# Attention block loop on the tensor engine: score look-ahead, the order of score, max-tile and product matmuls, and the step of the row-max transposes

A Trainium2 kernel in raw Bass, reviewed for correctness before it was run.

## The reference

~~~python
import numpy as np
import jax
import jax.numpy as jnp
def _softmax(x, axis=-1):
    return jax.nn.softmax(x, axis=axis)
def _gelu(x):
    return jax.nn.gelu(x, approximate=True)
def _silu(x):
    return jax.nn.silu(x)
def _sigmoid(x):
    return jax.nn.sigmoid(x)
def _layernorm(x, axis=-1, eps=1e-05):
    m = jnp.mean(x, axis=axis, keepdims=True)
    v = jnp.var(x, axis=axis, keepdims=True)
    return (x - m) / jnp.sqrt(v + eps)
def _scatter_add(tgt, idx, src, axis=0):
    return tgt.at[idx].add(src)
def _segment_sum(src, seg, n):
    return jax.ops.segment_sum(src, seg, n)
kernel_name = 'mk_seq_preln_d1_jaxref_r8_f2b9a6'
def setup_inputs(seed: int=0):
    np.random.seed(seed)
    _w = jnp.asarray
    def _L0_attn_setup():
        import jax, jax.numpy as jnp
        import numpy as np
        D_MODEL = 256
        N_HEADS = 16
        N_KV = 4
        GROUP = N_HEADS // N_KV
        D_K = D_MODEL // N_HEADS
        D_V = D_MODEL // N_KV
        THETA = 10000.0
        Q_DIM = N_HEADS * D_K
        K_DIM = N_KV * D_K
        V_DIM = N_KV * D_V
        def _apply_rope(t, sin, cos):
            half = t.shape[-1] // 2
            x1, x2 = (t[..., :half], t[..., half:])
            rot = jnp.concatenate([-x2, x1], axis=-1)
            return t * cos + rot * sin
        key = jax.random.key(seed)
        k1, k2, k3 = jax.random.split(key, 3)
        x = jax.random.normal(k1, (2, 256, D_MODEL), dtype=jnp.float32)
        W_attn = jax.random.normal(k2, (D_MODEL, Q_DIM + K_DIM + V_DIM), dtype=jnp.float32) * 0.02
        W_out = jax.random.normal(k3, (N_HEADS * D_V, D_MODEL), dtype=jnp.float32) * 0.02
        b_out = jnp.zeros((D_MODEL,), dtype=jnp.float32)
        return {'x': x, 'W_attn': W_attn, 'W_out': W_out, 'b_out': b_out}
    _L0_attn_in = _L0_attn_setup()
    def _L0_ffn_setup():
        import jax, jax.numpy as jnp
        import numpy as np
        EPS = 1e-08
        def _quantize(w):
            gamma = jnp.mean(jnp.abs(w))
            return jnp.clip(jnp.round(w / (gamma + EPS)), -1.0, 1.0)
        def _bitlinear(x, w):
            return jnp.matmul(x, _quantize(w).T)
        key = jax.random.key(seed)
        k1, k2, k3, k4 = jax.random.split(key, 4)
        d, h = (256, 704)
        x = jax.random.normal(k1, (4, 256, d), dtype=jnp.float32)
        w1 = jax.random.normal(k2, (h, d), dtype=jnp.float32)
        w2 = jax.random.normal(k3, (h, d), dtype=jnp.float32)
        w3 = jax.random.normal(k4, (d, h), dtype=jnp.float32)
        return {'x': x, 'w1': w1, 'w2': w2, 'w3': w3}
    _L0_ffn_in = _L0_ffn_setup()
    _d = {'L0_attn_x': _L0_attn_in['x'], 'L0_attn_W_attn': _L0_attn_in['W_attn'], 'L0_attn_W_out': _L0_attn_in['W_out'], 'L0_attn_b_out': _L0_attn_in['b_out'], 'L0_ffn_w1': _L0_ffn_in['w1'], 'L0_ffn_w2': _L0_ffn_in['w2'], 'L0_ffn_w3': _L0_ffn_in['w3']}
    _x0 = _d['L0_attn_x']
    _d['L0_attn_x'] = jax.random.normal(jax.random.fold_in(jax.random.key(seed), 1), (1, 2048, 256), dtype=_x0.dtype)
    del _x0
    return _d
def reference(L0_attn_x, L0_attn_W_attn, L0_attn_W_out, L0_attn_b_out, L0_ffn_w1, L0_ffn_w2, L0_ffn_w3):
    def _L0_attn_ref(x, W_attn, W_out, b_out):
        import jax, jax.numpy as jnp
        import numpy as np
        D_MODEL = 256
        N_HEADS = 16
        N_KV = 4
        GROUP = N_HEADS // N_KV
        D_K = D_MODEL // N_HEADS
        D_V = D_MODEL // N_KV
        THETA = 10000.0
        Q_DIM = N_HEADS * D_K
        K_DIM = N_KV * D_K
        V_DIM = N_KV * D_V
        def _apply_rope(t, sin, cos):
            half = t.shape[-1] // 2
            x1, x2 = (t[..., :half], t[..., half:])
            rot = jnp.concatenate([-x2, x1], axis=-1)
            return t * cos + rot * sin
        B, L, _ = x.shape
        qkv = x @ W_attn
        q = qkv[..., :Q_DIM].reshape(B, L, N_HEADS, D_K).transpose(0, 2, 1, 3)
        k = qkv[..., Q_DIM:Q_DIM + K_DIM].reshape(B, L, N_KV, D_K).transpose(0, 2, 1, 3)
        v = qkv[..., Q_DIM + K_DIM:].reshape(B, L, N_KV, D_V).transpose(0, 2, 1, 3)
        inv_freq = 1.0 / THETA ** (jnp.arange(0, D_K, 2, dtype=jnp.float32) / D_K)
        freqs = jnp.arange(L, dtype=jnp.float32)[:, None] * inv_freq[None, :]
        ang = jnp.concatenate([freqs, freqs], axis=-1)
        sin, cos = (jnp.sin(ang), jnp.cos(ang))
        q = _apply_rope(q.astype(jnp.float32), sin, cos).astype(x.dtype)
        k = _apply_rope(k.astype(jnp.float32), sin, cos).astype(x.dtype)
        qg = q.reshape(B, N_KV, GROUP, L, D_K)
        scores = jnp.einsum('bkgqd,bkld->bkgql', qg, k) / D_K ** 0.5
        probs = jax.nn.softmax(scores, axis=-1)
        ctx = jnp.einsum('bkgql,bkle->bkgqe', probs, v)
        ctx = ctx.reshape(B, N_HEADS, L, D_V).transpose(0, 2, 1, 3).reshape(B, L, N_HEADS * D_V)
        return ctx @ W_out + b_out
    def _L0_ffn_ref(x, w1, w2, w3):
        import jax, jax.numpy as jnp
        import numpy as np
        EPS = 1e-08
        def _quantize(w):
            gamma = jnp.mean(jnp.abs(w))
            return jnp.clip(jnp.round(w / (gamma + EPS)), -1.0, 1.0)
        def _bitlinear(x, w):
            return jnp.matmul(x, _quantize(w).T)
        x1 = _bitlinear(x, w1)
        x2 = _bitlinear(x, w2)
        hidden = jax.nn.sigmoid(x1) * x2
        return _bitlinear(hidden, w3)
    x = L0_attn_x
    x = x + _L0_attn_ref(_layernorm(x, axis=-1), L0_attn_W_attn, L0_attn_W_out, L0_attn_b_out)
    x = x + _L0_ffn_ref(_layernorm(x, axis=-1), L0_ffn_w1, L0_ffn_w2, L0_ffn_w3)
    return x
_drawn_inputs = setup_inputs
def setup_inputs(seed=0):
    import zlib
    import numpy as np
    out = dict(_drawn_inputs(seed))
    spreads = {'L0_attn_b_out': (0.0, 0.304)}
    factors = {'L0_attn_W_attn': 6.77, 'L0_attn_W_out': 7.555}
    for name, (base, spread) in spreads.items():
        noise = np.random.default_rng([zlib.crc32(name.encode()), seed]).standard_normal(out[name].shape)
        drawn = base * np.exp(spread * noise) if base else spread * noise
        out[name] = jnp.asarray(drawn.astype(out[name].dtype))
    for name, factor in factors.items():
        out[name] = (out[name] * factor).astype(out[name].dtype)
    return out
~~~

## The kernel before

This version passed the check below.

Parts that the change does not touch are left out, as marked.

~~~python
import concourse.bass as bass
from concourse import mybir
from contextlib import ExitStack
import numpy as np
fp32 = mybir.dt.float32
bf16 = mybir.dt.bfloat16
fp16 = mybir.dt.float16
u32 = mybir.dt.uint32
ALU = mybir.AluOpType
ACT = mybir.ActivationFunctionType
AX = mybir.AxisListType
L, D = 2048, 256
NH, NKV, DK, DV = 16, 4, 16, 64
HF = DK // 2
FF = 704
P = 128
NT = L // P
NC = L // 512
DC = D // P
NB = NH * NC
STEPS = NT // 2
KROWS = 6 * DK
MROW = KROWS
QROWS = KROWS + 4
SHIFT = 8.3125
VW = 130
POOLW = 736
FCH = [(i * P, min(P, FF - i * P)) for i in range((FF + P - 1) // P)]
OC = NH * DV // P
AHEAD = 14
LASTW = 512
ROUNDED = (3, 5)
NR = NC * 3
PSLOTS = 6
TERMS = [(0, 0), (0, 1), (1, 0), (1, 1), (0, 2), (2, 0)]
def layer(nc, x, w_qkv, w_out, b_out, w1t, w2t, w3t, cos_t, sin_t, ksin_t, ident, out):
    q_parts = nc.dram_tensor("q_parts", (3, NH, 2, HF, L), bf16, kind="Internal").ap()
    k_parts = nc.dram_tensor("k_parts", (3, NKV * DK, L), bf16, kind="Internal").ap()
    ctx = ExitStack()
    with ctx:
        def sb(name, shape, dt):
            return ctx.enter_context(nc.sbuf_tensor(name, shape, dt))
        def sem(name):
            return ctx.enter_context(nc.semaphore(name))
        QC = sb("QC", [P, NB, 512], bf16)
        KA = sb("KA", [P, NKV * L], bf16)
        VP = sb("VP", [P, NT, NKV, VW], fp16)
        PF = sb("PF", [P, 4, 1024], fp32)
        PR = sb("PR", [P, 4, 1024], fp16)
        PH = sb("PH", [P, 2, 1024], fp16)
        MX = sb("MX", [P, 4, 4], fp32)
        NM = sb("NM", [P, 4], fp32)
        R1 = sb("R1", [P, 4], fp32)
        MP = sb("MP", [P, 4, 4], bf16)
        EV = sb("EV", [P, 4, 129], fp32)
        CS = sb("CS", [P, 4, DV], fp32)
        RR = sb("RR", [P, 4], fp32)
        XS = sb("XS", [P, NT, D], fp32)
        WO = sb("WO", [P, 2, OC, D], fp16)
        WT = sb("WT", [P, 2 * DC * FF + len(FCH) * D], fp16)
# ... lines 61 to 63 left out
        PT = sb("PT", [P, PSLOTS, 3, 512], bf16)
        XNT = sb("XNT", [P, DC, L], fp32)
        ID = sb("ID", [P, P], fp32)
        IDB = sb("IDB", [P, P], bf16)
        IDH = sb("IDH", [P, P], fp16)
        ONES = sb("ONES", [P, P], fp32)
        BO = sb("BO", [P, D], fp32)
        ST = sb("ST", [P, NT, 6], fp32)
        MV = sb("MV", [P, NT, 2], fp32)
        RS = sb("RS", [P, 6, NT], fp32)
        WS = sb("WS", [P, 16], fp32)
        AM = sb("AM", [P, 2], fp32)
        YS = sb("YS", [P, 1], fp32)
        WC = sb("WC", [P, 8], fp32)
        SC = sb("SC", [P, 8], fp32)
        QCF = QC[:, :, :].rearrange("p b n -> p (b n)").bitcast(fp32)
        XN = PF[:, :, :].rearrange("p a b -> p (a b)").rearrange("p (t n) -> p t n", t=NT)
        VF = PF[:, :, :].rearrange("p a b -> p (a b)")
        COS = WO[:, :, :, :].rearrange("p w c n -> p (w c n)").bitcast(fp32)
        SIN = WT[:, 0:2 * L].bitcast(fp32)
        KSIN = QCF[:, 8192:10240]
        RT = QCF[:, 10240:15360].rearrange("p (s n) -> p s n", n=512)
        WQ = PR[:, :, :].rearrange("p a b -> p (a b)").bitcast(fp32)[:, 0:1280].rearrange("p (c n) -> p c n", c=DC)
        QF = QC[:, :, :].rearrange("p b n -> p (b n)").bitcast(fp16)\
            .rearrange("p (b w i e) -> p b w i e", b=NB, w=2, i=4)
        CT = KA[:, :].bitcast(fp16).rearrange("p (r i w c t) -> p r i w c t", r=2, i=2, w=2, c=OC)
        CTW = KA[:, :].bitcast(u32).rearrange("p (r i n) -> p r i n", r=2, i=2)
        WR = XNT[:, 1, :]
# ... lines 92 to 94 left out
        HP = QCF[:, 0:6144].bitcast(fp16).rearrange("p (r q f t) -> p r q f t", r=2, q=2, f=len(FCH))
        SG = QCF[:, 8192:9216].rearrange("p (r t) -> p r t", r=2)
        HD = QCF[:, 9216:11264].rearrange("p (r t) -> p r t", r=4)
        PHI = PF[:, :, :].rearrange("p a b -> p (a b)").bitcast(bf16)\
            .rearrange("p (a b two) -> p a b two", a=4, two=2)[:, :, :, 1]
        PTF = PT[:, :, :, :].rearrange("p a b c -> p (a b c)").bitcast(fp32)
        RW1, RW2, RW3 = PTF[:, 0:DC * FF], PTF[:, DC * FF:2 * DC * FF], \
            PTF[:, 2 * DC * FF:2 * DC * FF + len(FCH) * D]
        PS = ctx.enter_context(nc.psum_tensor("PS", [P, 8, 512], fp32))
        SCO = PS[:, 0:4, :]
        ACC = PS[:, 6:8, :].rearrange("p b (i n) -> p (b i) n", i=2)
        MT = PS[:, 4, :].bitcast(bf16)
# ... lines 107 to 117 left out
        (k_in, k_ones, amax_d, aall_p, vscale, v_hi, vp_ready) = map(sem, (
            "k_in", "k_ones", "amax_d", "aall_p", "vscale", "v_hi", "vp_ready"))
        (wabs, wsum, wgam, w_tern) = map(sem, ("wabs", "wsum", "wgam", "w_tern"))
        s_ready = sem("s_ready")
        e_done = sem("e_done")
        x_ready = sem("x_ready")
        x_read = sem("x_read")
        nm_d = sem("nm_d")
        mt_ready = sem("mt_ready")
        m_rows = sem("m_rows")
        r_pool = sem("r_pool")
        r_dve = sem("r_dve")
        p_round = sem("p_round")
        pv_done = sem("pv_done")
        evac = sem("evac")
        rr_d = sem("rr_d")
        cs_p = sem("cs_p")
# ... lines 135 to 144 left out
        def kv_of(b):
            return b // (NB // NKV)
        def max_tiles(s):
            return [(1 if s < 1 else 2, (2 * s + AHEAD) % 16 + n) for n in range(2)]
        def high_part(s):
            return PH[:, ROUNDED.index(s) % 2, :] if s in ROUNDED else PHI[:, s % 4, :]
        def exponentials(eng, b, s):
            if s in ROUNDED:
                eng.wait_ge(p_round, len(ROUNDED) * b + ROUNDED.index(s) + 1)
            else:
                eng.wait_ge(e_done, 8 * b + s + 1)
        def rotated(i):
            return (None, i, 64) if i < NC else ((i - NC) % 2, (i - NC) // 2, P)
        def q_bank(j, half):
            return (6, 0, 2, 0)[j] + half
        def sent(i):
            before = [16 * (1 if n < NC else 3) for n in range(i % PSLOTS, i + 1, PSLOTS)]
            return parts_out[i % PSLOTS], sum(before)
        def v_part(h, at):
# ... lines 164 to 166 left out
        def context_half(eng, copy, done, words, m, i, hp):
# ... lines 168 to 171 left out
            if words:
                copy(CTW[rows, m % 2, i, :], banks.rearrange("p b n -> p (b n)").bitcast(u32)).then_inc(done, 1)
            else:
                copy(CT[rows, m % 2, i, :, :, :].rearrange("p w c t -> p (w c t)"),
                     banks.rearrange("p b n -> p (b n)").bitcast(fp16)).then_inc(done, 1)
        @block.sync
        def _(sp):
# ... lines 179 to 190 left out
            def send(i):
# ... lines 192 to 194 left out
                if half is None:
                    sp.dma_start(k_parts[:, :, tok].rearrange("q r n -> r q n"), PT[0:64, i % PSLOTS, :, :]
                                 ).then_inc(parts_out[i % PSLOTS], 16)
                else:
                    for q in range(3):
                        sp.dma_start(q_parts[q, :, half, :, tok], PT[:, i % PSLOTS, q, :]
# ... lines 201 to 211 left out
            for j in range(NC):
                for i in range(NC + (2 * j + 1 if j else 0), min(NC + 2 * j + 3, NR)):
                    send(i)
                for i in (NC + 2 * j, NC + 2 * j + 1):
# ... lines 216 to 239 left out
        def _(pool):
# ... lines 241 to 269 left out
            pool.wait_ge(rw_zero, 1)
            def pool_block(b, first=False, width=POOLW):
                for s in range(STEPS):
                    t = 8 * b + s
                    exponentials(pool, b, s)
                    if not (first and s < 4):
                        pool.wait_ge(pv_done, t - 3)
                    nc.gpsimd.tensor_tensor(PR[:, s % 4, 0:width], PF[:, s % 4, 0:width], high_part(s)[:, 0:width],
                                            ALU.subtract).then_inc(r_pool, 1)
                    if s == 3 and not first:
                        add_parts(b - 1)
            def add_parts(b):
                pool.wait_ge(evac, b + 1)
                nc.gpsimd.tensor_tensor(CS[:, :, :], EV[:, :, 0:DV], EV[:, :, DV + 1:129], ALU.add).then_inc(cs_p, 1)
            pool_block(0, first=True)
            with pool.Fori(1, NB - 2) as b:
                pool_block(b)
# ... lines 287 to 296 left out
        def _(act):
# ... lines 298 to 334 left out
            def take_out(b):
                act.wait_ge(pv_done, 8 * b + 8)
                nc.scalar.copy(EV[:, :, :], ACC[:, :, 0:129]).then_inc(evac, 1)
            def max_rows(b):
                act.wait_ge(mt_ready, b + 1)
                nc.scalar.copy(QC[MROW:MROW + 4, bass.ds(b, 1), :].rearrange("p o n -> p (o n)"),
                               MT[MROW:MROW + 4, 0:512]).then_inc(m_rows, 1)
            def context_high(b):
                act.wait_ge(norm_d, b + 1)
# ... lines 344 to 346 left out
            def sum_abs(m):
                act.wait_ge(rw_in[m], 16 if m < 2 else 32)
                if m == 2:
                    act.wait_ge(rw_zero, 1)
                nc.scalar.activation(w_abs[m].rearrange("p c n -> p (c n)").bitcast(bf16), (RW1, RW2, RW3)[m],
                                     ACT.Abs, accum_out=WS[:, m:m + 1]).then_inc(wabs, 1)
            def act_block(b, first=False, ahead=2):
                for s in range(STEPS):
                    t = 8 * b + s
                    act.wait_ge(s_ready, t + 1)
                    if first and s in (0, 2):
                        act.wait_ge(vp_ready, 1 + s // 2)
                    if not (first and s < 4):
                        act.wait_ge(pv_done, t - 3)
                    nc.scalar.activation(PF[:, s % 4, :].rearrange("p (k n) -> p k n", k=2),
                                         SCO[:, 2 * (s % 2):2 * (s % 2) + 2, :], ACT.Exp).then_inc(e_done, 1)
                    if s in ROUNDED:
                        act.wait_ge(e_done, t + 1)
                        nc.scalar.copy(PH[:, ROUNDED.index(s) % 2, :], PF[:, s % 4, :]).then_inc(p_round, 1)
                    if s == 1 and not first:
                        take_out(b - 1)
                    if s == 6 and ahead >= 1:
                        max_rows(b + 1)
                    if s == 7 and not first:
                        context_high(b - 1)
                    if first and s in (3, 5, 7):
                        sum_abs((s - 3) // 2)
                    if s == 4 and ahead == 0:
                        act.wait_ge(wo_scale, 1)
                        nc.scalar.activation(WO[:, 0, :, :].rearrange("p c n -> p (c n)"), WR, ACT.Copy,
# ... lines 377 to 380 left out
            max_rows(0)
            act_block(0, first=True)
            with act.Fori(1, NB - 2) as b:
                act_block(b)
            act_block(NB - 2, ahead=1)
            act_block(NB - 1, ahead=0)
            take_out(NB - 1)
            def norm_high(j):
# ... lines 389 to 408 left out
            NG = NC * len(FCH)
# ... lines 410 to 422 left out
        def _(dve):
# ... lines 424 to 454 left out
            def rope(i):
# ... lines 456 to 463 left out
                if half is None:
# ... lines 465 to 467 left out
                    need(step(nc.vector.tensor_tensor(RT[0:64, p2, :], kp[64:128, :], KSIN[64:128, tok], ALU.mult)))
                else:
                    dve.wait_ge(q_ready, j + 1)
                    qa, qb = PS[:, q_bank(j, half), :], PS[:, q_bank(j, 1 - half), :]
                    step(nc.vector.tensor_tensor(RT[:, p1, :], qa, COS[:, tok], ALU.mult))
                    need(step(nc.vector.tensor_tensor(RT[:, p2, :], qb, SIN[:, tok], ALU.mult)))
                nc.vector.tensor_tensor(RT[0:rows, 4 + i % 3, :], RT[0:rows, p1, :], RT[0:rows, p2, :],
                                        ALU.subtract if half == 0 else ALU.add).then_inc(roped, 1)
            layer_norm(0)
            dve.wait_ge(id_in, 16)
# ... lines 478 to 494 left out
            def maximum(b, u):
                dve.wait_ge(x_ready, 16 * b + u + 1)
                if u == 0 and not (isinstance(b, int) and b == 0):
                    dve.wait_ge(nm_d, 5 * b - 4)
                nc.vector.tensor_reduce(MX[:, u // 4, u % 4:u % 4 + 1], PS[:, 4 + u % 2, :], AX.X,
                                        ALU.max).then_inc(x_read, 1)
            def split_max(b, k):
                if k == 0:
                    dve.wait_ge(x_read, 16 * b + 16)
                    ins = nc.vector.tensor_reduce(NM[:, :], MX[:, :, :], AX.X, ALU.max, negate=True)
                else:
                    dve.wait_ge(nm_d, 5 * b + k)
                    ins = (None,
# ... lines 508 to 512 left out
            def normalise(b, k):
                if k == 0:
                    dve.wait_ge(evac, b + 1)
                    nc.vector.reciprocal(RR[:, :], EV[:, :, DV]).then_inc(rr_d, 1)
                else:
                    dve.wait_ge(rr_d, b + 1)
                    dve.wait_ge(cs_p, b + 1)
# ... lines 520 to 527 left out
            def ternary(i, k):
# ... lines 529 to 531 left out
                elif k == 1:
                    need(step(nc.vector.tensor_scalar(raw, raw, 1.0, 12582912.0, ALU.min, ALU.add)))
                else:
                    nc.vector.tensor_scalar(q.rearrange("p c n -> p (c n)"), raw, -12582912.0, None,
                                            ALU.add).then_inc(w_tern, 1)
            def weights(at):
                if at == 2:
                    dve.wait_ge(wsum, 1)
                    need(step(nc.vector.tensor_scalar(WS[:, 8:11], PS[:, 4, 256:259], 1.0 / (D * FF), 1e-8,
                                                      ALU.mult, ALU.add)))
                    nc.vector.reciprocal(WS[:, 12:15], WS[:, 8:11]).then_inc(wgam, 1)
                    dve.wait_ge(wgam, 1)
                if at in (4, 5):
                    dve.wait_ge(wo_in, 16)
# ... lines 546 to 558 left out
                if at in (13, 14):
                    h = slice((at - 13) * OC // 2, (at - 12) * OC // 2)
                    dve.wait_ge(wo_hi, 1)
                    nc.vector.scalar_tensor_tensor(
                        out=WO[:, 1, h, :], in0=WR.rearrange("p (c n) -> p c n", c=OC)[:, h, :], scalar=WC[:, 5:6],
                        in1=WO[:, 0, h, :], op0=ALU.mult, op1=ALU.subtract).then_inc(wo_lo, 1)
            def dve_block(b, first=False, ahead=2):
                width = POOLW if ahead >= 2 else LASTW
                for s in range(STEPS):
                    t = 8 * b + s
                    exponentials(dve, b, s)
                    if not (first and s < 4):
                        dve.wait_ge(pv_done, t - 3)
                    nc.vector.tensor_tensor(PR[:, s % 4, width:], PF[:, s % 4, width:], high_part(s)[:, width:],
                                            ALU.subtract).then_inc(r_dve, 1)
                    if not first and s in (4, 5):
                        normalise(b - 1, s - 4)
                    for n, (d, u) in enumerate(max_tiles(s)):
                        if d <= ahead:
                            maximum(b + d, u)
                        if ahead >= 1 and 1 <= 2 * s + n <= 5:
                            split_max(b + 1, 2 * s + n - 1)
                    if s == STEPS - 1 and not first:
                        context_low(b - 1)
                    if ahead < 2:
                        weights(8 * (1 - ahead) + s)
            def power_of_two(c, done):
                need(step(nc.vector.tensor_scalar(c[:, 2:3].bitcast(u32), c[:, 1:2].bitcast(u32), 0x7f800000, None,
# ... lines 587 to 609 left out
            for u in range(AHEAD):
                maximum(1, u)
            dve_block(0, first=True)
            with dve.Fori(1, NB - 2) as b:
                dve_block(b)
            dve_block(NB - 2, ahead=1)
            dve_block(NB - 1, ahead=0)
            dve.wait_ge(wo_scale, 2)
            def norm_low(j):
# ... lines 619 to 629 left out
                if n % 2 == 0 and n < NT - 2:
                    for hp in range(2):
                        context_half(dve, nc.vector.tensor_copy, ct_d, True, n // 2 + 1, 0, hp)
                dve.wait_ge(y_ready, n + 1)
                dve.wait_ge(bo_p, n + 1)
                need(step(nc.vector.scalar_tensor_tensor(
                    out=XS[:, n, :], in0=PS[:, 4 + n % 2, 0:D], scalar=YS[:, 0:1], in1=XS[:, n, :],
                    op0=ALU.mult, op1=ALU.add)))
                need(step(nc.vector.bn_stats(ST[:, n, :], XS[:, n, :])))
                nc.vector.bn_aggr(MV[:, n, :], ST[:, n, :]).then_inc(y_read, 1)
                if n % 4 == 3:
                    dve.wait_ge(y_read, n + 1)
                    rstd(n // 4, std2_a, NC + n // 4 + 1)
                    normalised(n // 4, X2, x2_ready)
                if n % 4 == 1 and n >= 5:
                    norm_low(n // 4 - 1)
                if n == 10:
                    for k in range(3):
                        ternary(2, k)
            NG = NC * len(FCH)
            def hidden_lo(i):
                j, f = divmod(i, len(FCH))
                rows = FCH[f][1]
                dve.wait_ge(hh_a, i + 1)
                nc.vector.tensor_tensor(HP[0:rows, j % 2, 1, f, :], HD[0:rows, i % 4, :], HP[0:rows, j % 2, 0, f, :],
                                        ALU.subtract).then_inc(hl_d, 1)
            def results(j):
                for i in range(4):
                    n = 4 * j + i
                    dve.wait_ge(o_ready, n + 1)
                    nc.vector.tensor_tensor(XS[:, n, :], XS[:, n, :], PS[:, 6 + n % 2, 0:D], ALU.add).then_inc(o_sb, 1)
            for i in range(NG):
                if i == 2:
                    norm_low(NC - 1)
                rows = FCH[i % len(FCH)][1]
                dve.wait_ge(sig_a, i + 1)
                if i >= 4:
                    dve.wait_ge(hl_d, i - 3)
                nc.vector.tensor_tensor(HD[0:rows, i % 4, :], SG[0:rows, i % 2, :], PS[0:rows, 2 * (i % 3) + 1, :],
                                        ALU.mult).then_inc(hid_d, 1)
                if i >= 1:
                    hidden_lo(i - 1)
                if i % len(FCH) == len(FCH) - 1 and i >= len(FCH):
                    results(i // len(FCH) - 1)
            hidden_lo(NG - 1)
            results(NC - 1)
        @block.tensor
        def _(pe):
            def q_tile(j):
                if j == 3:
                    pe.wait_ge(roped, NC + 4)
                for half in range(2):
                    for c in range(DC):
                        last = nc.tensor.matmul(PS[:, q_bank(j, half), :], WQ[:, c, P * (1 + half):P * (2 + half)],
                                                XNT[:, c, j * 512:(j + 1) * 512], start=c == 0, stop=c == DC - 1)
                last.then_inc(q_ready, 1)
            def v_tile(n):
                if n == 0:
                    pe.wait_ge(roped, NC + 2)
                if n >= 2:
                    pe.wait_ge(v_sb, n - 1)
                for i in range(2):
                    tt = 2 * n + i
                    for c in range(DC):
                        last = nc.tensor.matmul(PS[:, 6 + n % 2, i * D:(i + 1) * D], XNT[:, c, tt * P:(tt + 1) * P],
                                                WQ[:, c, 3 * P:3 * P + NKV * DV], start=c == 0, stop=c == DC - 1)
                last.then_inc(v_ready, 1)
            pe.wait_ge(id_in, 16)
            for j in range(NC):
                tok = slice(j * 512, (j + 1) * 512)
                if j >= 2:
                    pe.wait_ge(xnt_a, 2 * (j - 1))
                for i in range(4):
                    n = 4 * j + i
                    pe.wait_ge(xn_ready, n + 1)
                    for c in range(DC):
                        last = nc.tensor.transpose(PS[:, 2 * (j % 2) + c, i * P:(i + 1) * P],
                                                   XN[:, n, c * P:(c + 1) * P], ID[:])
                last.then_inc(tr_ready, 1)
                if j == 0:
                    pe.wait_ge(wq_in, 16)
                pe.wait_ge(xnt_a, 2 * (j + 1))
                if j >= 2:
                    pe.wait_ge(roped, j - 1)
                for c in range(DC):
                    last = nc.tensor.matmul(PS[:, 4 + j % 2, :], WQ[:, c, 0:P], XNT[:, c, tok],
                                            start=c == 0, stop=c == DC - 1)
                last.then_inc(k_ready, 1)
                if j == 1:
                    q_tile(0)
            for j in (1, 2):
                q_tile(j)
            for n in range(2 * NC):
                v_tile(n)
                if n == 4:
                    q_tile(3)
            def max_tile(b, u):
                i, c = divmod(u, 4)
                if not (isinstance(b, int) and b == 0 and u < 2):
                    pe.wait_ge(x_read, 16 * b + u - 1)
                nc.tensor.matmul(PS[:, 4 + u % 2, :],
                                 QC[0:KROWS, bass.ds(b, 1), i * P:(i + 1) * P].rearrange("p o n -> p (o n)"),
                                 KA[0:KROWS, bass.ds(kv_of(b) * L + c * 512, 512)],
                                 start=True, stop=True).then_inc(x_ready, 1)
            def max_transposes(b):
                pe.wait_ge(nm_d, 5 * b + 5)
                for i in range(4):
                    last = nc.tensor.transpose(MT[MROW:MROW + 4, i * P:(i + 1) * P], MP[:, i, :], IDB[:])
                last.then_inc(mt_ready, 1)
            def scores(b, s):
                for k in range(2):
                    last = nc.tensor.matmul(SCO[:, 2 * (s % 2) + k, :],
                                            KA[0:QROWS, bass.ds(kv_of(b) * L + (2 * s + k) * P, P)],
                                            QC[0:QROWS, bass.ds(b, 1), :].rearrange("p o n -> p (o n)"),
                                            start=True, stop=True)
                last.then_inc(s_ready, 1)
            def product(b, s, k):
                for i in range(4):
                    col = k * 512 + i * P
                    for w, (p, cols) in enumerate(((high_part(s), 129), (PR[:, s % 4, :], 65 if s in ROUNDED else 129))):
                        last = nc.tensor.matmul(
                            ACC[:, i, 0:cols], p[:, col:col + P],
                            VP[:, 2 * s + k, bass.ds(kv_of(b), 1), 0:cols].rearrange("p o e -> p (o e)"),
                            start=(s == 0 and k == 0 and i % 2 == 0 and w == 0),
                            stop=(s == STEPS - 1 and k == 1 and w == 1), skip_group_check=True)
                return last
            def tile(b, s, n, ahead):
                d, u = max_tiles(s)[n]
                if d <= ahead:
                    max_tile(b + d, u)
            def pe_block(b, first=False, ahead=2):
                for s in range(STEPS):
                    t = 8 * b + s
                    if s < STEPS - 2 or ahead >= 1:
                        pe.wait_ge(e_done, t + 1)
                        if s < STEPS - 2:
                            scores(b, s + 2)
                        else:
                            if s == STEPS - 2:
                                pe.wait_ge(m_rows, b + 2)
                            scores(b + 1, s - (STEPS - 2))
                    if s != 5:
                        tile(b, s, 0, ahead)
                    if s == 1 and ahead == 1:
                        pe.wait_ge(ones_set, 1)
                        pe.wait_ge(wabs, 3)
                        pe.wait_ge(x_read, 16 * NB)
                        nc.tensor.matmul(PS[:, 4, 256:259], ONES[:], WS[:, 0:3], start=True, stop=True).then_inc(wsum, 1)
                    if s == 4 and ahead == 1:
                        pe.wait_ge(wgam, 1)
                    if s == 0 and not first:
                        pe.wait_ge(evac, b)
                    pe.wait_ge(r_pool, t + 1)
                    product(b, s, 0)
                    if s == 5:
                        if ahead >= 2:
                            pe.wait_ge(m_rows, b + 2)
                        tile(b, s, 0, ahead)
                    tile(b, s, 1, ahead)
                    pe.wait_ge(r_dve, t + 1)
                    product(b, s, 1).then_inc(pv_done, 1)
                    if s == 4 and ahead >= 1:
                        if ahead >= 2:
                            pe.wait_ge(x_read, 16 * (b + 2) + max_tiles(4)[0][1] + 1)
                        max_transposes(b + 1)
            pe.wait_ge(k_in, 16 * len(TERMS))
            pe.wait_ge(roped, NC)
            pe.wait_ge(q_in[0], 16 * len(TERMS))
            pe.wait_ge(k_ones, 1)
            pe.wait_ge(idb_set, 2)
            pe.wait_ge(cst_set, 2)
            for u in range(16):
                max_tile(0, u)
            pe.wait_ge(x_read, 16)
            max_transposes(0)
            pe.wait_ge(m_rows, 1)
            pe.wait_ge(roped, NR)
            pe.wait_ge(q_in[1], 16 * len(TERMS))
            for u in range(AHEAD):
                max_tile(1, u)
                if u in (0, 6):
                    scores(0, u // 6)
            pe.wait_ge(vp_ready, 2)
            pe.wait_ge(v_sb, 2 * NC)
            pe.wait_ge(q_in[2], 16 * len(TERMS))
            pe_block(0, first=True)
            pe.wait_ge(q_in[3], 16 * len(TERMS))
            pe.wait_ge(q_in[4], 16 * len(TERMS))
            with pe.Fori(1, NB - 3, 2) as b:
                pe_block(b)
                pe_block(b + 1)
            pe_block(NB - 3)
            pe_block(NB - 2, ahead=1)
            pe_block(NB - 1, ahead=0)
            def turn(m):
                if m >= 1:
                    pe.wait_ge(ct_a, 2 * m)
                    pe.wait_ge(ct_d, 2 * m)
                pe.wait_ge(ctx_lo, (NH - 1) * NC + m // 2 + 1)
                for h in range(NH):
                    hp, c = h % 2, h // 2
                    for w in range(2):
                        last = nc.tensor.transpose(
                            PS[:, 2 * hp + w, c * P // 2:(c + 1) * P // 2].bitcast(fp16),
                            QF[:, h * NC + m // 2, w, 2 * (m % 2):2 * (m % 2) + 2, :].rearrange("p i e -> p (i e)"),
                            IDH[:])
                last.then_inc(ct_ready, 1)
            def project(n):
                pe.wait_ge((ct_d, ct_a)[n % 2], 2 * (n // 2 + 1))
                if n >= 2:
                    pe.wait_ge(y_read, n - 1)
                for c in range(OC):
                    for k, (w, v) in enumerate(((0, 0), (0, 1), (1, 0))):
                        last = nc.tensor.matmul(PS[:, 4 + n % 2, 0:D], CT[:, n // 2 % 2, n % 2, w, c, :],
                                                WO[:, v, c, :], start=(c == 0 and k == 0),
                                                stop=(c == OC - 1 and k == 2))
                last.then_inc(y_ready, 1)
            def second_turn(j):
                if j >= 1:
                    pe.wait_ge(t2_lo, 2 * j)
                for c in range(DC):
                    for i in range(4):
                        pe.wait_ge(x2_ready, 4 * j + i + 1)
                        last = nc.tensor.transpose(PS[:, 6 + c, i * P:(i + 1) * P],
                                                   X2[:, 4 * j + i, c * P:(c + 1) * P], ID[:])
                    last.then_inc(t2_ready, 1)
            pe.wait_ge(e_done, 8 * NB)
            turn(0)
            pe.wait_ge(wo_lo, 2)
            for m in range(NT // 2):
                if 0 < m < NT // 2 - 1:
                    turn(m + 1)
                project(2 * m)
                if m == 0:
                    turn(1)
                if m % 2 == 0 and m >= 2:
                    second_turn(m // 2 - 1)
                project(2 * m + 1)
            def up(i):
                j, f = divmod(i, len(FCH))
                h0, rows = FCH[f]
                tok = slice(j * 512, (j + 1) * 512)
                if i >= 3:
                    pe.wait_ge(hid_d, i - 2)
                for w, wq in enumerate((W1Q, W2Q)):
                    for c in range(DC):
                        for k, part in enumerate((T2H, T2L)):
                            last = nc.tensor.matmul(PS[0:rows, 2 * (i % 3) + w, :], wq[:, c, h0:h0 + rows],
                                                    part[:, c, tok], start=(c == 0 and k == 0),
                                                    stop=(c == DC - 1 and k == 1))
                last.then_inc(g_ready, 1)
            def down(j):
                pe.wait_ge(hl_d, (j + 1) * len(FCH))
                for i in range(4):
                    n = 4 * j + i
                    if n >= 2:
                        pe.wait_ge(o_sb, n - 1)
                    for f, (_, rows) in enumerate(FCH):
                        for k in range(2):
                            last = nc.tensor.matmul(PS[:, 6 + n % 2, 0:D], HP[0:rows, j % 2, k, f, i * P:(i + 1) * P],
                                                    W3Q[0:rows, f, :], start=(f == 0 and k == 0),
                                                    stop=(f == len(FCH) - 1 and k == 1))
                    last.then_inc(o_ready, 1)
            pe.wait_ge(w_tern, 3)
            for j in range(NC):
                if j == 0:
                    pe.wait_ge(y_read, NT)
                pe.wait_ge(t2_lo, 2 * (j + 1))
                for f in range(len(FCH)):
                    up(j * len(FCH) + f)
                    if j == 0 and f == 2:
                        second_turn(NC - 1)
                if j == 1:
                    pe.wait_ge(t2_lo, 2 * NC)
                if j >= 1:
                    down(j - 1)
            down(NC - 1)
def kernel(**inputs):
    import concourse.bacc as bacc
    from concourse.bass_utils import run_bass_kernel_spmd
    def arr(name):
        return np.ascontiguousarray(inputs["L0_" + name])
    w = arr("attn_W_attn")
    qd, kd = NH * DK, NKV * DK
    qcols = np.arange(qd).reshape(NH, 2, HF)
    kcols = qd + np.arange(kd).reshape(NKV, 2, HF)
    order = np.concatenate([kcols.ravel(), kcols[:, ::-1].ravel(), qcols[:, 0].ravel(), qcols[:, 1].ravel(),
                            np.arange(qd + kd, w.shape[1])])
    inv = (np.float32(1.0) / np.float32(10000.0) ** (np.arange(0, DK, 2, dtype=np.float32) / np.float32(DK)))
    ang = inv.astype(np.float32)[:, None] * np.arange(L, dtype=np.float32)[None, :]
    half = np.float32(DK ** -0.25)
    arrays = {
        "x": arr("attn_x").reshape(L, D),
        "w_qkv": np.ascontiguousarray(w[:, order]),
        "w_out": arr("attn_W_out"),
        "b_out": arr("attn_b_out").reshape(1, D),
        "w1t": np.ascontiguousarray(arr("ffn_w1").T),
        "w2t": np.ascontiguousarray(arr("ffn_w2").T),
        "w3t": np.ascontiguousarray(arr("ffn_w3").T),
        "cos_t": np.tile(np.cos(ang) * half, (P // HF, 1)),
        "sin_t": np.tile(np.sin(ang) * half, (P // HF, 1)),
        "ksin_t": np.tile(np.concatenate([np.sin(ang) * -half, np.sin(ang) * half]), (NKV, 1)),
        "ident": np.eye(P, dtype=np.float32),
    }
    nc = bacc.Bacc("TRN2", target_bir_lowering=False, num_devices=1)
    args = [nc.dram_tensor(n + "_dram", a.shape, fp32, kind="ExternalInput").ap() for n, a in arrays.items()]
    out = nc.dram_tensor("out_dram", (L, D), fp32, kind="ExternalOutput").ap()
    layer(nc, *args, out)
    r = run_bass_kernel_spmd(nc, [{n + "_dram": a for n, a in arrays.items()}], core_ids=[0])
    return r.results[0]["out_dram"].reshape(1, L, D)
~~~

## The change

The tensor engine now runs its score matmuls three steps ahead of the products instead of two. From step 1 on, they are issued between the two product halves, so the engine has useful work while the vector engine finishes the second half of the low parts. The row-max transposes move from the end of step 4 to the end of step 3, and the wait for the bank they borrow moves from step 5 to step 4, because the next block's scores now start at step 5. One extra score step is issued before block 0 to fill the deeper pipeline.

~~~diff
--- before.py
+++ after.py
@@ -756,42 +756,49 @@
             def tile(b, s, n, ahead):
                 d, u = max_tiles(s)[n]
                 if d <= ahead:
                     max_tile(b + d, u)
+            def later_scores(b, s, ahead):
+                if s < STEPS - 3 or ahead >= 1:
+                    pe.wait_ge(e_done, 8 * b + s + 2)
+                    if s < STEPS - 3:
+                        scores(b, s + 3)
+                    else:
+                        if s == STEPS - 3:
+                            pe.wait_ge(m_rows, b + 2)
+                        scores(b + 1, s - (STEPS - 3))
             def pe_block(b, first=False, ahead=2):
                 for s in range(STEPS):
                     t = 8 * b + s
-                    if s < STEPS - 2 or ahead >= 1:
-                        pe.wait_ge(e_done, t + 1)
-                        if s < STEPS - 2:
-                            scores(b, s + 2)
-                        else:
-                            if s == STEPS - 2:
-                                pe.wait_ge(m_rows, b + 2)
-                            scores(b + 1, s - (STEPS - 2))
-                    if s != 5:
+                    if s != 4:
                         tile(b, s, 0, ahead)
+                    if s == 0:
+                        later_scores(b, s, ahead)
+                        tile(b, s, 1, ahead)
+                        if not first:
+                            pe.wait_ge(evac, b)
                     if s == 1 and ahead == 1:
                         pe.wait_ge(ones_set, 1)
                         pe.wait_ge(wabs, 3)
                         pe.wait_ge(x_read, 16 * NB)
                         nc.tensor.matmul(PS[:, 4, 256:259], ONES[:], WS[:, 0:3], start=True, stop=True).then_inc(wsum, 1)
-                    if s == 4 and ahead == 1:
-                        pe.wait_ge(wgam, 1)
-                    if s == 0 and not first:
-                        pe.wait_ge(evac, b)
                     pe.wait_ge(r_pool, t + 1)
                     product(b, s, 0)
-                    if s == 5:
+                    if s > 0:
+                        later_scores(b, s, ahead)
+                    if s == 4:
                         if ahead >= 2:
                             pe.wait_ge(m_rows, b + 2)
                         tile(b, s, 0, ahead)
-                    tile(b, s, 1, ahead)
+                    if s > 0:
+                        tile(b, s, 1, ahead)
                     pe.wait_ge(r_dve, t + 1)
                     product(b, s, 1).then_inc(pv_done, 1)
-                    if s == 4 and ahead >= 1:
+                    if s == 3 and ahead >= 1:
                         if ahead >= 2:
-                            pe.wait_ge(x_read, 16 * (b + 2) + max_tiles(4)[0][1] + 1)
+                            pe.wait_ge(x_read, 16 * (b + 2) + max_tiles(3)[0][1] + 1)
+                        else:
+                            pe.wait_ge(wgam, 1)
                         max_transposes(b + 1)
             pe.wait_ge(k_in, 16 * len(TERMS))
             pe.wait_ge(roped, NC)
             pe.wait_ge(q_in[0], 16 * len(TERMS))
@@ -811,8 +818,10 @@
                     scores(0, u // 6)
             pe.wait_ge(vp_ready, 2)
             pe.wait_ge(v_sb, 2 * NC)
             pe.wait_ge(q_in[2], 16 * len(TERMS))
+            pe.wait_ge(e_done, 1)
+            scores(0, 2)
             pe_block(0, first=True)
             pe.wait_ge(q_in[3], 16 * len(TERMS))
             pe.wait_ge(q_in[4], 16 * len(TERMS))
             with pe.Fori(1, NB - 3, 2) as b:
~~~

## The check

The check is the build for the chip, then a run in the instruction-level simulator with its race detector on. The run must end, and the outputs must be finite and agree with the reference within bounds. The ways it can end:

A. it passes
B. a data race: two accesses to the same memory (SBUF, PSUM or DRAM) that nothing orders, a PSUM bank conflict among them
C. a semaphore race: a wait that different increments can meet, or an increment or clear that is not ordered with a wait and can change what the wait sees
D. deadlock or hang: instructions wait on each other for ever, whether the build finds the cycle, the simulator stops, or the run times out
E. NaN or inf turns up in an output or on the way
F. wrong values: finite, but they differ from the reference by more than the check allows
G. a read of memory that was never written or still holds another tile's data, or an access out of bounds
H. the build refuses the kernel: no space, an operand or instruction that the hardware rules do not allow, or a check of the builder such as low-precision accumulation
I. the chip stops the program with an error

## The review, before the run

**SCO banks 0–3.**
- PE writes pair `s % 2`; ACT reads it with `ACT.Exp`. At step s, `later_scores` writes step s+3 into pair (s+1)%2, last read by the exponential of step s+1.
- `pe.wait_ge(e_done, 8 * b + s + 2)` is exactly that exponential.
- Across blocks, s = 5, 6, 7 issue steps 0, 1, 2 of block b+1 after `e_done` reaches 8b+7, 8b+8 and 8b+9. The last is the exponential of (b+1, 0), which frees pair 0.
- Start: steps 0 and 1 come from the `AHEAD` loop, and step 2 follows `pe.wait_ge(e_done, 1)`. Block 0 at s = 0 then issues step 3.
- With `ahead=0`, only s < 5 issues, ending at step 7. Every step is issued once and in order, so `s_ready` counts hold.

**Deadlock through the deeper look-ahead (least trusted place).** The second product of step s now waits for the exponential of step s+1.
- That exponential needs scores issued at s−2 and `pv_done` up to step s−3; both are earlier in PE order.
- After s = 1, `take_out(b-1)` needs `pv_done` 8b, already reached. PE waits `evac` only after issuing scores (b, 3).
- After s = 6, `max_rows(b+1)` needs `mt_ready` b+2, produced at the end of PE step 3. PE waits `m_rows` in step 4. ACT reaches it through exponential 6, whose scores were issued at PE step 3 and whose `pv_done` need is 8b+3. There is no cycle.
- After s = 7, `context_high(b-1)` needs `normalise(b-1, 1)` in DVE step 5. That runs before DVE step 5's max tiles, and the step-4 tiles it follows are issued at PE step 4.
- In the last block, ACT waits `wo_scale` after exponential 4. DVE step 5 needs `p_round` from after that wait, so a DVE producer sits at step 4 or earlier and needs at most `pv_done` 8·63+1. PE step 4's wait on exponential 5 closes no cycle.
- In block 0, `sum_abs` waits on weight loads. Their issue is in omitted lines, but those buffers depend on part transfers that come before the block.

**Bank 4, shared by even max tiles and MT.**
- At the end of s = 3 the last even tile issued is u = 4 of block b+2. The wait is 16(b+2)+5, exactly DVE's read of u = 4, in DVE step 3.
- The next bank-4 write is u = 6 at s = 4, behind `pe.wait_ge(m_rows, b + 2)`, so ACT has finished reading MT. u = 5 and u = 7 use bank 5.
- `nm_d` reaches 5(b+1)+5 at DVE step 2, since `split_max` runs for 2s+n = 1..5. The transposes at step 3 are not too early.
- With `ahead=1`, the `wsum` matmul at s = 1 is read by DVE `weights(2)`. PE waits `wgam` before transposing, so moving that wait into the `else` branch keeps the order.

**Max-tile order.** s = 4 defers n = 0; s = 0 issues both tiles early, before the `evac` wait. Order by u is preserved, and each `x_read` wait names the tile two back. For u = 14 at s = 0 that is u = 12, read in DVE step 7 of the previous block.

**Row-max rows of QC.** Scores of b+1 begin at s = 5 behind `pe.wait_ge(m_rows, b + 2)`. `max_rows(0)` gives 1, so `max_rows(b+1)` gives b+2. The s = 6 and 7 scores follow on the same engine.

**Q arrival.** The new early read is scores (1, 2) inside block 0, before the `q_in[3]` and `q_in[4]` waits. It reads QC block 1, which `max_tile(1, u)` and the old scores (1, 0) already read there.

**Buffers left alone.** PF, PR and PH reuse still hangs on `pv_done`. The ACC `evac` wait still precedes `product(b, 0, 0)`. `product` k = 1 still waits `r_dve`. MP is read one step earlier, which widens the margin before its rewrite.

**Numerics and build.** The same matmuls use the same operands, and ACC keeps its accumulation order and start flags. Shapes are unchanged, and the register expressions in `Fori` have forms already used.

Chances: A 89%, B 3%, C 1%, D 4%, E 0.5%, F 1%, G 0.5%, H 0.8%, I 0.2%.

Forecast: A

## The result

The version failed with a data race.

~~~text
RaceCondition: Single-core race (core 0)
WRITE(CS) without proper synchronization with prior op READ(CS) which is DVE instruction #216, but this WRITE is only synchronized with DVE instructions through #214.
Prior Instruction I-1443 : DVE TensorTensor out=[dt.float16@QC_set:R[DVE_tmp_1456][[32768, 128], [1, 256]]] in=[dt.float32@CS_set:[[256, 128], [1, 256]], dt.float16@QC_set:R[DVE_tmp_1450][[32768, 128], [1, 256]]] op=AluOpType.subtract  update:S[ctx_lo]++1
Current Instruction I-323 :  PL TensorTensor wait:S[evac]>=R[Pool_Pool___fori_287_i_snap_290] out=[dt.float32@CS_set:[[256, 128], [1, 256]]] in=[dt.float32@EV_set:[[516, 128], [129, 4], [1, 64]], dt.float32@EV_set+65:[[516, 128], [129, 4], [1, 64]]] op=AluOpType.add  update:S[cs_p]++1
~~~

## The repair

A later version passed the same check. Against the failing version:

~~~diff
--- before.py
+++ after.py
@@ -572,19 +572,19 @@
                     nc.vector.tensor_tensor(PR[:, s % 4, width:], PF[:, s % 4, width:], high_part(s)[:, width:],
                                             ALU.subtract).then_inc(r_dve, 1)
                     if not first and s in (4, 5):
                         normalise(b - 1, s - 4)
                     for n, (d, u) in enumerate(max_tiles(s)):
                         if d <= ahead:
                             maximum(b + d, u)
                         if ahead >= 1 and 1 <= 2 * s + n <= 5:
                             split_max(b + 1, 2 * s + n - 1)
-                    if s == STEPS - 1 and not first:
+                    if s == STEPS - 2 and not first:
                         context_low(b - 1)
                     if ahead < 2:
                         weights(8 * (1 - ahead) + s)
             def power_of_two(c, done):
                 need(step(nc.vector.tensor_scalar(c[:, 2:3].bitcast(u32), c[:, 1:2].bitcast(u32), 0x7f800000, None,
                                                   ALU.bitwise_and)))
                 need(step(nc.vector.tensor_scalar(c[:, 3:4], c[:, 2:3], 2.0 ** -100, 2.0 ** 126, ALU.max, ALU.min)))
                 need(step(nc.vector.reciprocal(c[:, 4:5], c[:, 3:4])))
                 step(nc.vector.tensor_scalar(c[:, 6:7], c[:, 3:4], 2.0 ** -13, None, ALU.mult))
~~~

## Why

**The fault.** `CS` has a single copy, `[P, 4, DV]`, with no block index. Pool overwrites it in block b at `if s == 3 and not first: add_parts(b - 1)`. The only wait there is `pool.wait_ge(evac, b + 1)` with b−1 put in, so `evac` ≥ b.

The previous contents are last read by `context_low(b-2)`. DVE ran it in block b−1 under `if s == STEPS - 1 and not first:`, in the loop the final work of step 7. Its body is not printed. The message identifies it by its operands: fp16 `QC` gets `CS` minus fp16 `QC`, with an update of `ctx_lo`. Pool's add has no wait on `ctx_lo`.

`evac` ≥ b does not cover that read. `take_out(b-1)` waits `pv_done` 8b, which is `product(b-1, 7, 1)`, behind `r_dve` ≥ 8b. That count comes from DVE's step-7 subtract, which precedes `context_low` in DVE order. Pool's own `pv_done` wait at s = 3 is also 8b and gives no more.

**Before the change.** The order came indirectly, through Pool's exponential wait at step 3:
- The step is in `ROUNDED`, so Pool waits `p_round`, and ACT had to run exponential 3 on `scores(b, 3)`.
- PE issued those scores at step 1, after `product(b, 0, 1)` and its wait `r_dve` ≥ 8b+1.
- That is DVE's subtract at step 0 of block b, which stands after `context_low(b-2)`.

**After the change.** `if s == 0:` with `later_scores(b, s, ahead)` issues `scores(b, 3)` at step 0, before PE waits for `r_dve` 8b+1. The newest DVE event PE has then seen is the wait of tile u = 14 of block b+1: `x_read` ≥ 16(b+1)+13, which is DVE's `maximum` u = 12. DVE's step 7 in the loop runs subtract, `maximum` u = 12, `maximum` u = 13, `context_low`. The u = 12 reduction is two instructions before `context_low`, which fits "through #214" against the read at #216. Matching the numbers to these instructions is an inference.

No such read exists for the add in block 1. The earliest pair is `context_low(0)` in DVE block 1 against `add_parts(1)` in Pool block 2. The message does not say which trip it caught.

**The repair.** The one changed line moves `context_low` to the end of DVE step 6. DVE's step-7 subtract now stands after it. The chain becomes `context_low(b-2)`, step-7 subtract, `r_dve` 8b, `product(b-1, 7, 1)`, `pv_done` 8b, `take_out(b-1)`, `evac` b, Pool's add.

This is a real ordering edge, so the repair cures the fault. It hangs on the very semaphore that the add waits for, not on how early scores are issued. The three-step look-ahead stays, and `ctx_lo` still rises once per `context_low` call, so its counts do not move.

DVE can wait for ACT's high part at step 6. `context_high` follows exponential 7, whose scores are issued at PE step 4 and whose `pv_done` need is 8b+7 − 3 = 8b+4, from products of step 3. None of that needs DVE to be past step 6.

**Not involved.** The moved `max_transposes`, the moved `wgam` and `m_rows` waits, and the extra `scores(0, 2)` play no part in this chain, and the repair leaves them alone. A wait on `ctx_lo` before Pool's add would be another cure (not run).

## On a chip

The missing order is real on the chip too: the engines run independently and meet only through semaphores (the Trainium skill, "Trainium Architecture — The Big Picture"), and an early Pool write would make the low part come from the next block's `CS`, giving wrong values without an error. By the code, Pool must first wait for tile 14, `scores(b, 3)`, exponential 3, its rounding copy and a Pool subtract, while DVE has only one reduction and one subtract left, so harm would need an unusual DVE delay. No chip run is shown.

## The review in hindsight

The review closed reuse with "Buffers left alone. PF, PR and PH reuse still hangs on `pv_done`." `CS` is not in that list, nor anywhere else in the review. The assumption was that a buffer whose lines are unchanged keeps its ordering.

The edge that remains, and falls short, was already on the page: "For u = 14 at s = 0 that is u = 12, read in DVE step 7 of the previous block." It was used only for the order of the max tiles. It was not asked what DVE still had to do after that read, although `context_low(b - 1)` visibly stands after the maxima in step 7.

The body of `context_low` is left out, so its read of `CS` could only be suspected. The writer is visible, however: one copy of `CS`, rewritten each block by `add_parts`, whose own wait is on `evac` alone. Asking what proves the previous `CS` is finished leads to `pv_done` 8b, hence the step-7 subtract, which falls short of the end of DVE step 7. The rest had come through `scores(b, 3)` at PE step 1, and the change moved that to step 0.

The checks of score banks, max tiles and deadlock are consistent with the repair, which keeps that code and passes.

## What to carry to other kernels

When a change issues work earlier on one engine, list what every consumer of that work learned indirectly from its old place, including consumers on other engines and buffers the change never names. For each single-copy buffer rewritten per trip, find the wait that proves its last reader is done, and check that a reader on a compute engine stands before the signalling instruction in its own engine's order. Tying that reader to the semaphore the writer already waits on, as the repair does, keeps the order independent of look-ahead depth.
